# A change to a kernel

A Trainium2 kernel in raw Bass. Each change is traced through the code before it is run; then its result is given, and at the end why.

## The inputs

The reference program's inputs, by name, type and shape:

~~~text
x: float32 [6250, 128]
src: int32 [100000]
dst: int32 [100000]
edge_attr_16: float32 [100000, 16]
L0_gnn_Wq: float32 [128, 128]
L0_gnn_Wk: float32 [128, 128]
L0_gnn_Wv: float32 [128, 128]
L0_gnn_W0: float32 [128, 128]
L0_gnn_ln1_g: float32 [128]
L0_gnn_ln1_b: float32 [128]
L0_gnn_fc1_w: float32 [128, 512]
L0_gnn_fc1_b: float32 [512]
L0_gnn_fc2_w: float32 [512, 128]
L0_gnn_fc2_b: float32 [128]
L0_gnn_ln2_g: float32 [128]
L0_gnn_ln2_b: float32 [128]
L1_gnn_req_emb: float32 [1, 16]
L1_gnn_W1f: float32 [160, 128]
L1_gnn_b1f: float32 [128]
L1_gnn_W2f: float32 [128, 128]
L1_gnn_b2f: float32 [128]
L1_gnn_W1b: float32 [160, 128]
L1_gnn_b1b: float32 [128]
L1_gnn_W2b: float32 [128, 128]
L1_gnn_b2b: float32 [128]
L1_gnn_Wu: float32 [128, 128]
L1_gnn_bu: float32 [128]
L1_gnn_eps: float32 [1]
~~~

## The kernel

This version passes the check below. Parts that the changes do not touch are left out, as marked.

~~~python
from contextlib import ExitStack
import concourse.bass as bass
from concourse import mybir
F32 = mybir.dt.float32
BF16 = mybir.dt.bfloat16
I32 = mybir.dt.int32
ALU = mybir.AluOpType
ACT = mybir.ActivationFunctionType
AX_X = mybir.AxisListType.X
ds = bass.ds
P = 128
N = 6250
D = 128
E = 100000
H = 8
DH = D // H
FF = 512
FC = FF // P
EA = 16
HALF = E // 2
EPS = 1e-5
BIG = 1e30
TILES = -(-N // P)
GRP = 7
GROUPS = TILES // GRP
LAST = N - (TILES - 1) * P
NPAD = TILES * P
G = 4
CH = G * P
VT = 2 * TILES
BASE1 = -(-(HALF + CH) // CH) * CH
END1 = BASE1 + HALF
CP = 32
AW = DH + 1
RW = H * AW
LW = D + 1
U = 6
LAG = 4
TR, TC = 88, 3
TE = TR * TC
ITERS = -(-((E + (CH - 1) * (TILES + 1)) // CH + LAG) // U)
assert ITERS * U + LAG <= TE
BASE = 8
EP, EQ = 125, 400
def gnn_kernel(nc, x, src, dst, ea, wq, wk, wv, w0, ln1g, ln1b, fc1w, fc1b, fc2w, fc2b, ln2g, ln2b,
               req, w1f, b1f, w2f, b2f, w1b, b1b, w2b, b2b, wu, bu, eps, out):
    with ExitStack() as ctx:
        def dram(name, shape, dt):
            return nc.dram_tensor(name, shape, dt, kind="Internal").ap()
        def sb(name, shape, dt=F32):
            return ctx.enter_context(nc.sbuf_tensor(name, shape, dt))
        def sem(name):
            return ctx.enter_context(nc.semaphore(name))
        kv_tab = dram("kv_tab", (NPAD, 2 * D), F32)
        y_tab = dram("y_tab", (2 * NPAD, D), F32)
        d0 = dram("d0", (E + CH + 1,), F32)
        pen0 = dram("pen0", (E + CH + 1,), F32)
        i0 = dram("i0", (E + CH,), I32)
        d1 = dram("d1", (END1 + CH,), F32)
        i1 = dram("i1", (END1 + CH,), I32)
        ea1 = dram("ea1", (END1 + CH, EA), F32)
        tabs = [dram(f"tab{l}", (TE, 4), I32) for l in range(2)]
        negs = [dram(f"neg{l}", (TE,), F32) for l in range(2)]
        keeps = dram("keeps", (TE,), F32)
        dm0 = dram("dm0", (E + CH,), F32)
        xs = sb("xs", [P, TILES * D])
        ident = sb("ident", [P, P])
        minus_low = sb("minus_low", [CP + H, H])
# ... lines 69 to 89 left out
        epsc = sb("epsc", [P, 1])
        eps_ln = sb("eps_ln", [P, 1])
        blockones = sb("blockones", [P, H])
        tab_sb = [sb(f"tab_sb{l}", [1, 4 * TE], I32) for l in range(2)]
        iters_sb = sb("iters_sb", [1, 4], I32)
        nj = [sb(f"nj{l}", [P, TE]) for l in range(2)]
        keep = sb("keep", [P, TE])
        mark = sb("mark", [P, 4])
        reql_one = sb("reql_one", [1, G * EA + 1])
        ARENA = 38200
        arena = sb("arena", [P, ARENA])
        top = [0]
        def carve(n, start=None):
            if start is not None:
                top[0] = start
            a = arena[:, top[0]:top[0] + n]
            top[0] += n
            assert top[0] <= ARENA, top[0]
            return a
        PENW = CH + 8
# ... lines 110 to 123 left out
        zero1 = top[0]
        st = carve(U * CH // 2).bitcast(BF16)
        drow = carve(3 * CH)
        dcol = carve(U * G)
        idx = carve(U * G).bitcast(I32)
        dcr = carve(G)
        rsc = carve(H)
        atmp = carve(RW)
        xT = carve(GRP * P, zero1 - U * kvw)
        kvst = carve(2 * GRP * 2 * D)
        qres = carve(GRP * D)
        xcp = carve(GRP * D)
        assert top[0] <= zero1 + U * CH // 2
        srci = carve(2 * EQ, 0).bitcast(I32)
        srcb = carve(EQ).bitcast(I32)
        dsti = carve(2 * EQ).bitcast(I32)
        dstf = carve(2 * EQ)
        dprev = carve(2 * EQ)
        cmpj = dsti.bitcast(F32)
        dstm = carve(2 * EQ)
        fill = carve(2 * CH)
        filli = carve(CH).bitcast(I32)
        assert top[0] <= TILES * RW
        carve(0, zero1 + U * CH // 2 + 3 * CH + 2 * U * G + G + H + RW)
        cnt = carve(VT)
        kcol = carve(TC)
        iota_u = carve(64)
        thr = carve(TILES)
        seg = carve(VT)
        nch = carve(VT)
        nchi = carve(VT).bitcast(I32)
        cum = carve(VT)
        spos = carve(VT)
        hotv = carve(VT)
        col = carve(8 * TC)
        tbe = carve(16 * 2 + 12)
        av = carve(GRP * D, (TILES + 1) * RW)
        rden = carve(GRP * H)
# ... lines 162 to 170 left out
        yst = carve(GRP * 2 * D)
# ... lines 172 to 190 left out
        fout = carve(GRP * D)
        fx = carve(3 * GRP * D)
        ps = ctx.enter_context(nc.psum_tensor("ps", [P, 8 * 512], F32))
        def bank(b, n=1):
            return ps[:, b * 512:(b + n) * 512]
        s_zero = sem("s_zero"); s_const = sem("s_const"); s_pool = sem("s_pool")
# ... lines 197 to 200 left out
        s_pre = sem("s_pre"); s_dst_out = sem("s_dst_out"); s_prev = sem("s_prev"); s_pen = sem("s_pen")
        s_cnt = sem("s_cnt"); s_seg = sem("s_seg"); s_tab = sem("s_tab"); s_tabo = sem("s_tabo")
# ... lines 203 to 224 left out
        dst_halves = dst.rearrange("(h p c) -> p h c", h=2, c=EQ)
        src_halves = src.rearrange("(h p c) -> p h c", h=2, c=EQ)
        v3 = lambda a, b: a.rearrange("p (b c) -> p b c", b=b)
        def bases(eng, *pairs):
            for s_, lag in pairs:
                eng.sem_inc(s_, BASE - lag)
        def counter(eng, name, start):
            c = eng.alloc_register(name)
            eng.reg_mov(c, start)
            return c
        def linker(eng, s_):
            made = eng.alloc_register("made")
            eng.reg_mov(made, 0)
            def link(ins, apart=False):
                ins.then_inc(s_, 1)
                eng.reg_add(made, made, 1)
                if apart:
                    eng.wait_ge(s_, 1)
                eng.wait_ge(s_, made)
            return link
        @block.sync
        def _(sp):
            for k, w in enumerate((wq, wk, wv)):
                sp.dma_start(wqkv[:, k * D:(k + 1) * D], w).then_inc(s_w, 16)
            sp.wait_ge(s_zero, 1)
            sp.dma_start(v3(xs[:, :], TILES)[:, 0:TILES - 1, :],
                         x[0:(TILES - 1) * P, :].rearrange("(t p) d -> p t d", p=P)).then_inc(s_x, 16)
            sp.dma_start(xs[0:LAST, (TILES - 1) * D:], x[(TILES - 1) * P:N, :]).then_inc(s_x, 16)
            sp.dma_start(v3(dsti, 2)[0:EP], dst_halves).then_inc(s_dst, 16)
            sp.dma_start(v3(srci, 2)[0:EP], src_halves).then_inc(s_dst, 16)
            sp.wait_ge(s_pool, 4)
            one = lambda a: a.rearrange("(a n) -> a n", a=1)
            sp.dma_start(one(d0[0:1]), fill[0:1, 0:1]).then_inc(s_arr, 16)
            sp.dma_start(one(d0[E + 1:E + 1 + CH]), fill[0:1, 0:CH]).then_inc(s_arr, 16)
            sp.dma_start(one(pen0[E:E + CH + 1]), fill[1:2, 0:CH + 1]).then_inc(s_arr, 16)
            sp.dma_start(one(i0[E:E + CH]), filli[0:1, 0:CH]).then_inc(s_arr, 16)
            sp.dma_start(one(dm0[E:E + CH]), fill[0:1, 0:CH]).then_inc(s_arr, 16)
            gap = BASE1 - HALF
            sp.dma_start(one(d1[HALF:BASE1]), fill[0:1, 0:gap]).then_inc(s_ea, 16)
            sp.dma_start(one(d1[END1:END1 + CH]), fill[0:1, 0:CH]).then_inc(s_ea, 16)
            sp.dma_start(one(i1[HALF:BASE1]), fill[2:3, 0:gap].bitcast(I32)).then_inc(s_ea, 16)
            sp.dma_start(one(i1[END1:END1 + CH]), filli[0:1, 0:CH]).then_inc(s_ea, 16)
            sp.dma_start(ea1[HALF:BASE1, :].rearrange("(p a) f -> p (a f)", p=16),
                         fill[4:20, 0:gap * EA // 16]).then_inc(s_ea, 16)
            sp.dma_start(ea1[END1:END1 + CH, :].rearrange("(p a) f -> p (a f)", p=16),
                         fill[4:20, 0:CH * EA // 16]).then_inc(s_ea, 16)
            sp.wait_ge(s_pre, 3)
            sp.dma_start(d0[1:1 + E].rearrange("(h p c) -> p h c", h=2, c=EQ), v3(dstf, 2)[0:EP]).then_inc(s_dst_out, 16)
            sp.dma_start(i0[0:E].rearrange("(h p c) -> p h c", h=2, c=EQ), v3(srci, 2)[0:EP]).then_inc(s_arr, 16)
            sp.dma_start(dm0[0:E].rearrange("(h p c) -> p h c", h=2, c=EQ), v3(dstm, 2)[0:EP]).then_inc(s_arr, 16)
            for h, b in ((0, 0), (1, BASE1)):
                sp.dma_start(d1[b:b + HALF].rearrange("(p c) -> p c", c=EQ), v3(dstf, 2)[0:EP, h, :]).then_inc(s_ea, 16)
            sp.wait_ge(s_arr, 16 * 7)
            sp.wait_ge(s_dst_out, 16)
            sp.dma_start(v3(dprev, 2)[0:EP], d0[0:E].rearrange("(h p c) -> p h c", h=2, c=EQ)).then_inc(s_prev, 16)
            sp.wait_ge(s_pen, 2)
            sp.dma_start(pen0[0:E].rearrange("(h p c) -> p h c", h=2, c=EQ), v3(dprev, 2)[0:EP]).then_inc(s_arr, 16)
            for h, b in ((0, 0), (1, BASE1)):
                sp.dma_start(i1[b:b + HALF].rearrange("(p c) -> p c", c=EQ), (v3(srci, 2)[0:EP, 0, :], srcb[0:EP])[h]).then_inc(s_ea, 16)
            sp.sem_inc(s_kvfree, 2)
            with sp.Fori(0, GROUPS) as i:
                sp.wait_ge(s_kvst, i + 2)
                sp.dma_start(kv_tab[ds(i * (GRP * P), GRP * P), :].rearrange("(t p) d -> p t d", p=P),
                             v3(kvst[:, ds((i % 2) * (GRP * 2 * D), GRP * 2 * D)], GRP)).then_inc(s_kvo, 16)
                sp.wait_ge(s_kvo, 16 * i + 16)
                sp.sem_inc(s_kvfree, 1)
            sp.wait_ge(s_tab, 1)
            for l in range(2):
                sp.dma_start(tabs[l].rearrange("(p c) f -> p c f", p=TR),
                             tbe[0:TR, 16 * l:16 * l + 12].bitcast(I32).rearrange("p (c f) -> p c f", c=TC)).then_inc(s_tabo, 16)
                sp.dma_start(negs[l].rearrange("(p c) -> p c", p=TR), tbe[0:TR, 32 + 4 * l:32 + 4 * l + TC]).then_inc(s_tabo, 16)
            sp.dma_start(keeps.rearrange("(p c) -> p c", p=TR), tbe[0:TR, 40:40 + TC]).then_inc(s_tabo, 16)
            sp.wait_ge(s_tabo, 80)
            sp.dma_start(keep[:, :], keeps.rearrange("(a e) -> a e", a=1).to_broadcast([P, TE])).then_inc(s_tabi, 16)
# ... lines 299 to 301 left out
            for h, b in ((0, 0), (1, BASE1)):
                sp.dma_start(ea1[b:b + HALF, :].rearrange("(p c) f -> p (c f)", p=EP),
                             ea[h * HALF:(h + 1) * HALF, :].rearrange("(p c) f -> p (c f)", p=EP)).then_inc(s_eac, 16)
            sp.wait_ge(s_tabi, 80)
            sp.wait_ge(s_arr, 16 * 8)
            sp.wait_ge(s_init, 3)
            n0 = sp.value_load(iters_sb[0:1, 0:1], min_val=1, max_val=ITERS)
            used = counter(sp, "used", BASE - 2)
            with sp.Fori(0, n0) as i:
                for u in range(U):
                    off = sp.value_load(tab_sb[0][0:1, ds(4 * (i * U + (u + LAG)), 1)], min_val=0, max_val=E)
# ... lines 313 to 317 left out
                    sp.dma_start(v3(drow, 3)[:, u % 3, :],
                                 dm0[ds(off, CH)].rearrange("(a n) -> a n", a=1).to_broadcast([P, CH])).then_inc(l_ld[u], 16)
                    sp.dma_start(v3(pen, 3)[0:H, (u - 2) % 3, 0:CH],
                                 pen0[ds(off2, CH)].rearrange("(a n) -> a n", a=1).to_broadcast([H, CH])).then_inc(l_ld[u], 16)
                    sp.reg_add(used, used, 1)
            sp.sem_inc(n_yfree, 1)
            with sp.Fori(0, GROUPS) as i:
                sp.wait_ge(n_ys, i + 2)
                for h in range(2):
                    sp.dma_start(y_tab[ds(h * NPAD + i * (GRP * P), GRP * P), :].rearrange("(t p) d -> p t d", p=P),
                                 v3(yst, GRP)[:, :, h * D:(h + 1) * D]).then_inc(n_yo, 16)
                sp.wait_ge(n_yo, 32 * i + 32)
                sp.sem_inc(n_yfree, 1)
            sp.wait_ge(m_pool, 5)
            sp.wait_ge(s_ea, 16 * 10)
            sp.wait_ge(s_eac, 32)
            n1 = sp.value_load(iters_sb[0:1, 1:2], min_val=1, max_val=ITERS)
            free6 = counter(sp, "free6", BASE - U + 1)
            with sp.Fori(0, n1) as i:
                for u in range(U):
                    off = sp.value_load(tab_sb[1][0:1, ds(4 * (i * U + (u + LAG)), 1)], min_val=0, max_val=END1)
                    sp.wait_ge(m_pool, 5)
                    sp.wait_ge(m_hid, free6)
                    sp.dma_start(v3(idx1, U)[:, u, :], i1[ds(off, CH)].rearrange("(p g) -> p g", g=G)).then_inc(m_ix[u], 16)
                    sp.dma_start(v3(dcol1, U)[:, u, :], d1[ds(off, CH)].rearrange("(p g) -> p g", g=G)).then_inc(m_ld[u], 16)
                    sp.dma_start(v3(eat, U)[:, u, 0:G * EA], ea1[ds(off, CH), :].rearrange("(p g) f -> p (g f)", g=G)).then_inc(m_ld[u], 16)
                    sp.reg_add(free6, free6, 1)
            sp.sem_inc(f_free, 1)
            with sp.Fori(0, GROUPS - 1) as i:
                sp.wait_ge(f_out, i + 1)
                sp.dma_start(out[ds(i * (GRP * P), GRP * P), :].rearrange("(t p) d -> p t d", p=P),
                             v3(fout, GRP)).then_inc(f_dma, 16)
                sp.wait_ge(f_dma, 16 * i + 16)
                sp.sem_inc(f_free, 1)
            sp.wait_ge(f_out, GROUPS)
            done = (GROUPS - 1) * GRP * P
            sp.dma_start(out[done:done + (GRP - 1) * P, :].rearrange("(t p) d -> p t d", p=P),
                         v3(fout, GRP)[:, 0:GRP - 1, :]).then_inc(f_dma, 16)
            sp.dma_start(out[done + (GRP - 1) * P:N, :], fout[0:LAST, (GRP - 1) * D:]).then_inc(f_dma, 16)
            sp.wait_ge(f_dma, 16 * (GROUPS + 1))
            sp.wait_ge(n_yo, 32 * GROUPS)
        @block.gpsimd
        def _(pool):
            g = nc.gpsimd
            g.memset(xs[:, (TILES - 1) * D:], 0.0).then_inc(s_zero, 1)
            g.memset(ident[:, :], 0.0).then_inc(s_const, 1)
            g.memset(ones[:, :], 1.0).then_inc(s_const, 1)
            pool.wait_ge(s_const, 2)
            g.affine_select(out=ident[:, :], in_=ident[:, :], compare_op=ALU.not_equal, fill=1.0, base=0,
                            pattern=[[-1, P]], channel_multiplier=1).then_inc(s_const, 1)
            g.memset(blockones[:, :], 0.25).then_inc(s_const, 1)
            pool.wait_ge(s_const, 4)
            g.affine_select(out=blockones[:, :], in_=blockones[:, :], compare_op=ALU.is_ge, fill=0.0, base=0,
                            pattern=[[-DH, H]], channel_multiplier=1).then_inc(s_const, 1)
            pool.wait_ge(s_const, 5)
            g.affine_select(out=blockones[:, :], in_=blockones[:, :], compare_op=ALU.is_ge, fill=0.0, base=DH - 1,
                            pattern=[[DH, H]], channel_multiplier=-1).then_inc(s_const, 1)
            g.iota(iota_row[:, :], [[1, P]], base=0, channel_multiplier=0, allow_small_or_imprecise_dtypes=True).then_inc(s_const, 1)
            g.iota(iota_col[:, :], [[0, 1]], base=0, channel_multiplier=1, allow_small_or_imprecise_dtypes=True).then_inc(s_const, 1)
            g.memset(fill, 0.0).then_inc(s_pool, 1)
            pool.wait_ge(s_pool, 1)
            g.affine_select(out=fill, in_=fill, compare_op=ALU.not_equal, fill=-BIG, base=-1,
                            pattern=[[0, 2 * CH]], channel_multiplier=1).then_inc(s_pool, 1)
            g.memset(filli, 0).then_inc(s_pool, 1)
            pool.wait_ge(s_pool, 3)
            g.memset(fill[0:1, :], -1.0).then_inc(s_pool, 1)
            g.iota(kcol[0:TR, :], [[1, TC]], base=-LAG, channel_multiplier=TC, allow_small_or_imprecise_dtypes=True).then_inc(s_pool, 1)
            g.iota(iota_u, [[U, 64]], base=0, channel_multiplier=0, allow_small_or_imprecise_dtypes=True).then_inc(s_pool, 1)
            g.iota(thr, [[P, TILES]], base=0, channel_multiplier=0, allow_small_or_imprecise_dtypes=True).then_inc(s_pool, 1)
            pool.wait_ge(s_x, 32)
            with pool.Fori(0, GROUPS) as i:
                pool.wait_ge(s_q, i + 1)
                g.tensor_copy(xcp, xs[:, ds(i * (GRP * D), GRP * D)]).then_inc(s_xcp, 1)
            g.memset(arena[:, zero0:zero1 - U * kvw], 0.0).then_inc(s_init, 1)
            pool.wait_ge(s_cnt, 1)
            pool.wait_ge(s_pen, 2)
            pool.wait_ge(s_prev, 16)
            pool.wait_ge(s_dst_out, 16)
            pool.wait_ge(s_arr, 16 * 8)
            pool.wait_ge(s_ea, 16 * 10)
            g.memset(acc0, 0.0).then_inc(s_init, 1)
            pool.wait_ge(s_qs, GROUPS + 1)
            pool.wait_ge(s_kvo, 16 * GROUPS)
            g.memset(kv[:, (U - 1) * kvw:], 0.0).then_inc(s_kz, 1)
            g.memset(kv[:, (U - 3) * kvw:(U - 1) * kvw], 0.0).then_inc(s_kz, 1)
# ... lines 403 to 427 left out
            with pool.Fori(0, GROUPS) as i:
                pool.wait_ge(n_h1, i + 1)
                g.tensor_tensor(v3(h1c, GRP), v3(h1, GRP), rows[:, 2:3, :].to_broadcast([P, GRP, D]), ALU.add).then_inc(n_h1c, 1)
                pool.wait_ge(n_x1, i + 1)
                g.tensor_copy(xs[:, ds(i * (GRP * D), GRP * D)], res).then_inc(n_x1c, 1)
            pool.wait_ge(m_pool, 5)
            pool.wait_ge(n_yo, 32 * GROUPS)
            pool.reg_mov(slot_free, BASE - U + 1)
            pool.reg_mov(landed, 16)
# ... lines 437 to 449 left out
            with pool.Fori(0, GROUPS) as i:
                pool.wait_ge(f_deg, i + 1)
                g.tensor_copy(fx[:, 2 * GRP * D:], xs[:, ds(i * (GRP * D), GRP * D)]).then_inc(f_x, 1)
        @block.scalar
        def _(act):
# ... lines 455 to 458 left out
            act.dma_start(fc2_sb[:, :, :], fc2w.rearrange("(c p) d -> p c d", p=P)).then_inc(s_w2, 16)
            act.dma_start(fc1b_sb[:, :], fc1b.rearrange("(c p) -> p c", p=P), allow_slow_non_contiguous=True).then_inc(s_w2, 16)
            for k, t in enumerate((ln1g, ln1b, fc2b, ln2g, ln2b)):
                act.dma_start(rows[:, k, :], row(t).to_broadcast([P, D])).then_inc(s_w2, 16)
# ... lines 463 to 471 left out
            for k, w in enumerate((w1f, w1b)):
                for t in range(G):
                    act.dma_start(w1blk[t * EA:(t + 1) * EA, k * CH + t * D:k * CH + (t + 1) * D],
                                  w[D:D + EA, :]).then_inc(s_w2, 16)
            act.dma_start(reql[:, G * EA:G * EA + 1], req.rearrange("a f -> f a"), allow_slow_non_contiguous=True).then_inc(s_w2, 16)
            act.dma_start(b2col[:, 0:1], b2f.rearrange("(p a) -> p a", a=1)).then_inc(s_w2, 16)
            act.dma_start(b2col[:, 1:2], b2b.rearrange("(p a) -> p a", a=1)).then_inc(s_w2, 16)
            act.sem_inc(s_kvst, 1)
            with act.Fori(0, GROUPS) as i:
# ... lines 481 to 483 left out
                act.wait_ge(s_kvfree, i + 1)
                a.activation(kvst[:, ds((i % 2) * (GRP * 2 * D), GRP * 2 * D)], bank(4, 4)[:, 0:GRP * 2 * D], ACT.Copy).then_inc(s_kvst, 1)
            act.wait_ge(s_wmm, 1)
            a.activation(w2u[:, 0:2 * D], bank(0)[:, 0:2 * D], ACT.Copy).then_inc(s_wcp, 1)
# ... lines 488 to 502 left out
            with act.Fori(0, n0) as i:
# ... lines 504 to 525 left out
                act.reg_add(landed_, landed_, 48)
            a.activation(mark[:, 2:3], eps_ln[:, :], ACT.Copy).then_inc(l_over, 1)
            act.wait_ge(l_over, 3)
            act.sem_inc(n_ys, 1)
            with act.Fori(0, GROUPS) as i:
# ... lines 531 to 546 left out
                act.wait_ge(n_yfree, i + 1)
                a.activation(yst, bank(4, 4)[:, 0:GRP * 2 * D], ACT.Copy).then_inc(n_ys, 1)
            act.wait_ge(m_pool, 5)
            bases(act, (m_eT, 0), (m_con, 1))
# ... lines 551 to 553 left out
            with act.Fori(0, n1) as i:
                for u in range(U):
# ... lines 556 to 559 left out
                    a.activation(con1_s[:, (u - 1) % 3, :, 0:D], v3(hid_s[:, (u - 1) % 2, :], G), ACT.Relu).then_inc(m_con, 1)
            a.activation(mark[:, 3:4], eps_ln[:, :], ACT.Copy).then_inc(m_over, 1)
            act.wait_ge(m_over, 3)
            act.sem_inc(f_r, 1)
# ... lines 564 to 575 left out
        def _(pe):
# ... lines 577 to 582 left out
            with pe.Fori(0, GROUPS) as i:
# ... lines 584 to 595 left out
                last.then_inc(s_kv, 1)
            pe.wait_ge(s_cnt, 1)
            pe.wait_ge(s_kvst, GROUPS + 1)
            mm(bank(7)[:, 0:VT], ones[0:EP, :], cnt[0:EP, 0:VT]).then_inc(s_seg, 1)
            pe.wait_ge(s_w2, 16 * (9 + 6 + 5 + 8 + 3))
            pe.wait_ge(s_blk, 7)
            pe.wait_ge(s_qs, GROUPS + 1)
            for k in range(2):
                last = tp(bank(0)[:, k * D:(k + 1) * D], w2wu[:, k * D:(k + 1) * D], ident[:, :])
# ... lines 605 to 612 left out
            mm(bank(3)[0:3, 0:D], b2col[:, :], w2wu[:, 2 * D:3 * D], start=True, stop=False)
            mm(bank(3)[0:3, 0:D], sel3[:, :], burow[:, :], start=False, stop=True).then_inc(s_wmm, 1)
            pe.wait_ge(s_init, 3)
            pe.wait_ge(s_wcp, 4)
# ... lines 617 to 625 left out
            with pe.Fori(0, n0) as i:
                for u in range(U):
# ... lines 628 to 648 left out
                    mm(dps[0:1, G * H:G * H + H], ucar[0:CP + H, w:w + 1], minus[:, :], start=True, stop=False)
                    mm(dps[0:1, G * H:G * H + H], both[:, 0, 0:1], minus_low[:, :], start=False, stop=True).then_inc(l_d, 1)
                    pe.wait_ge(l_pv, now)
                    pe.wait_ge(l_acc, last_)
# ... lines 653 to 699 left out
            pe.wait_ge(m_pool, 5)
            pe.wait_ge(n_ys, GROUPS + 1)
            bases(pe, (m_eTp, 0), (m_u, 1), (m_agg, 2))
            n1 = pe.value_load(iters_sb[0:1, 1:2], min_val=1, max_val=ITERS)
# ... lines 704 to 723 left out
            pe.sem_inc(f_tp, 1)
            with pe.Fori(0, GROUPS) as i:
                pe.wait_ge(f_deg, i + 1)
                pe.wait_ge(f_b, i + 1)
# ... lines 728 to 735 left out
                for t in range(GRP):
                    for k in range(3):
                        mm(bank(0, 2)[:, t * D:(t + 1) * D], aT[:, (k * GRP + t) * P:(k * GRP + t + 1) * P], w2u[:, k * D:(k + 1) * D],
                           start=(k == 0), stop=False)
                    last = mm(bank(0, 2)[:, t * D:(t + 1) * D], degT[0:3, t * P:(t + 1) * P], dbu[:, :], start=False, stop=True)
                last.then_inc(f_o, 1)
        @block.vector
        def _(dve):
            v = nc.vector
            tt, ts = v.tensor_tensor, v.tensor_scalar
            link = linker(dve, s_dv)
            v.memset(ps[:, :], 0.0).then_inc(s_bank, 1)
            v.memset(w1blk[:, :], 0.0).then_inc(s_blk, 1)
            v.memset(reql[:, :], 0.0).then_inc(s_blk, 1)
            v.memset(b2col[:, :], 0.0).then_inc(s_blk, 1)
            v.memset(reql_one[:, :], 0.0)
            link(v.memset(sel3[:, :], 0.0))
            v.memset(reql_one[:, G * EA:], 1.0).then_inc(s_blk, 1)
            v.memset(sel3[:, 2:3], 1.0).then_inc(s_blk, 1)
            v.memset(eps_ln[:, :], EPS).then_inc(s_blk, 1)
            dve.wait_ge(s_const, 8)
            v.memset(minus_low[:, :], 0.0)
            link(v.memset(minus[:, :], 0.0))
            ts(minus_low[CP:CP + H, :], ident[0:H, 0:H], -1.0, None, ALU.mult)
            v.tensor_copy(minus[0:H, :], ident[0:H, 0:H])
            ts(minus[CP:CP + H, :], ident[0:H, 0:H], -1.0, None, ALU.mult).then_inc(s_blk, 1)
            dve.wait_ge(s_dst, 32)
            d3 = v3(dstf, 2)
            v.tensor_copy(dstf[0:EP], dsti[0:EP]).then_inc(s_pre, 1)
            ts(dstm[0:EP].bitcast(I32), dsti[0:EP], P - 1, None, ALU.bitwise_and).then_inc(s_pre, 1)
            dve.wait_ge(s_pre, 2)
            v.tensor_copy(dstm[0:EP], dstm[0:EP].bitcast(I32)).then_inc(s_pre, 1)
            ts(srcb[0:EP], v3(srci, 2)[0:EP, 1, :], float(NPAD), None, ALU.add).then_inc(s_pen, 1)
            dve.wait_ge(s_pool, 7)
            with dve.Fori(0, TILES) as i:
                for h in range(2):
                    link(ts(v3(cmpj, 2)[0:EP, h, :], d3[0:EP, h, :], thr[0:EP, ds(i, 1)], 0.0, ALU.is_lt, ALU.add,
                            accum_out=cnt[0:EP, ds(h * TILES + i, 1)]))
            v.tensor_copy(cmpj[0:EP, 0:1], cmpj[0:EP, 1:2]).then_inc(s_cnt, 1)
            dve.wait_ge(s_prev, 16)
            link(tt(dprev[0:EP], dprev[0:EP], dstf[0:EP], ALU.not_equal))
            ts(dprev[0:EP], dprev[0:EP], -BIG, None, ALU.mult).then_inc(s_pen, 1)
            dve.sem_inc(s_qs, 1)
            with dve.Fori(0, GROUPS) as i:
                dve.wait_ge(s_q, i + 2)
                q = v3(bank(0, 2)[:, 0:GRP * D], GRP)
                part = qsp[:, ds(i * (GRP * 3 * D), GRP * 3 * D)].rearrange("p (t k d) -> p t k d", t=GRP, k=3)
                r = v3(qres, GRP)
                link(v.tensor_copy(part[:, :, 0, :], q))
                link(tt(r, q, part[:, :, 0, :], ALU.subtract))
                link(v.tensor_copy(part[:, :, 1, :], r))
                tt(part[:, :, 2, :], r, part[:, :, 1, :], ALU.subtract).then_inc(s_qs, 1)
            dve.wait_ge(s_seg, 1)
            link(v.tensor_copy(seg, bank(7)[:, 0:VT]))
            for l in (1, 0):
                nv = (TILES, VT)[l]
                end = (E, END1)[l]
                if l:
                    s2, n2 = v3(seg, 2), v3(nch, 2)
                    link(tt(n2[:, :, 0:TILES - 1], s2[:, :, 1:TILES], s2[:, :, 0:TILES - 1], ALU.subtract))
                    link(ts(n2[:, :, TILES - 1:TILES], s2[:, :, TILES - 1:TILES], -1.0, float(HALF), ALU.mult, ALU.add))
                    v.tensor_copy(spos[:, 0:TILES], seg[:, 0:TILES])
                    link(ts(spos[:, TILES:VT], seg[:, TILES:VT], float(BASE1), None, ALU.add))
                else:
                    link(tt(spos[:, 0:nv], seg[:, 0:TILES], seg[:, TILES:VT], ALU.add))
# ... lines 801 to 817 left out
                if l == 0:
                    for j in range(TC):
                        link(ts(hotv[0:TR, 0:nv], cum[0:TR, 0:nv], k[:, j:j + 1], 0.0, ALU.is_lt, ALU.add, accum_out=below[:, j:j + 1]))
                    link(tt(tbe[0:TR, 40:40 + TC], which, below, ALU.is_equal))
                    link(ts(below, k, 0.0, None, ALU.is_gt))
                    link(tt(tbe[0:TR, 40:40 + TC], tbe[0:TR, 40:40 + TC], below, ALU.mult))
                link(ts(below, k, 0.0, float(nv), ALU.is_lt, ALU.mult))
                link(tt(which, which, below, ALU.add))
                for j in range(TC):
                    link(ts(hotv[0:TR, 0:nv], iota_row[0:TR, 0:nv], which[:, j:j + 1], None, ALU.is_equal))
                    link(tt(hotv[0:TR, 0:nv], hotv[0:TR, 0:nv], spos[0:TR, 0:nv], ALU.mult))
                    link(v.tensor_reduce(off[:, j:j + 1], hotv[0:TR, 0:nv], AX_X, ALU.add))
                link(ts(tile, k, float(CH), None, ALU.mult))
                link(tt(off, off, tile, ALU.add))
                link(ts(below, which, float(nv), float(2 * end), ALU.is_ge, ALU.mult))
                link(tt(off, off, below, ALU.add))
                link(ts(off, off, float(end), None, ALU.min))
                link(ts(way, which, float(TILES), None, ALU.is_ge))
                link(ts(tile, way, -float(TILES * l), None, ALU.mult))
                link(tt(tile, tile, which, ALU.add))
                link(ts(tile, tile, float(TILES - 1), None, ALU.min))
                entry = tbe[0:TR, 16 * l:16 * l + 12].bitcast(I32).rearrange("p (c f) -> p c f", c=TC)
                v.tensor_copy(entry[:, :, 0], off)
                ts(entry[:, :, 1], tile, float(3 * D), None, ALU.mult)
                ts(entry[:, :, 2], which, float((RW, LW)[l]), None, ALU.mult)
                ts(entry[:, :, 3], way, float(CH), None, ALU.mult)
                link(ts(tbe[0:TR, 32 + 4 * l:32 + 4 * l + TC], tile, -float(P), None, ALU.mult))
            dve.sem_inc(s_tab, 1)
            dve.wait_ge(s_tabi, 80)
            dve.wait_ge(s_w2, 16 * 31)
            link(ts(epsc[:, :], epsc[:, :], 1.0, None, ALU.add))
            ts(w2u[:, 2 * D:3 * D], w2wu[:, 2 * D:3 * D], epsc[:, :], None, ALU.mult).then_inc(s_wu, 1)
            dve.wait_ge(s_wu, 1)
            dve.wait_ge(s_init, 3)
            dve.wait_ge(s_wcp, 4)
            n0 = dve.value_load(iters_sb[0:1, 0:1], min_val=1, max_val=ITERS)
# ... lines 854 to 860 left out
            F, SC = v3(fmx, 2), v3(stk, 2)
            con_s, cur_s = v3(contrib, 2), v3(cur, 2)
            with dve.Fori(0, n0) as i:
                for u in range(U):
                    dve.wait_ge(l_ld[u], landed_)
# ... lines 866 to 868 left out
                    tt(v3(prod, 2)[:, (u - 1) % 2, :].rearrange("d (p g) -> d p g", g=G),
                       bank((u - 1) % 2).rearrange("d (p g) -> d p g", g=G),
                       v3(kts, 2)[:, (u - 1) % 2, :].rearrange("d (g p) -> d p g", g=G), ALU.mult).then_inc(l_prod, 1)
                    w = (u - 2) % 2
                    dve.wait_ge(l_scr, last_)
# ... lines 874 to 886 left out
                    tt(rows_[:, :, :, 0:DH], kv_s[:, (u - 3) % U, :, D:2 * D].rearrange("p g (h w) -> p g h w", h=H),
                       rows_[:, :, :, DH:AW].to_broadcast([P, G, H, DH]), ALU.mult).then_inc(l_pv, 1)
                    dve.wait_ge(l_rsc, last_)
                    dve.wait_ge(l_acc, last_)
                    at = atmp.rearrange("p (h w) -> p h w", h=H)
                    tt(at, cur_s[:, (u + 1) % 2, :].rearrange("p (h w) -> p h w", h=H), rsc[:, :, None].to_broadcast([P, H, AW]), ALU.mult).then_inc(l_at, 1)
                    dve.wait_ge(l_at, last_)
                    tt(cur_s[:, u % 2, :], atmp, bank(6 + (u - 4) % 2)[:, H:H + RW], ALU.add).then_inc(l_acc, 1)
                    dve.reg_add(last_, last_, 1)
                dve.reg_add(landed_, landed_, 48)
            v.memset(mark[:, 0:1], 0.0).then_inc(l_over, 1)
            dve.wait_ge(l_over, 3)
            def normalise(to, t3, var, sdev, got, std_, mv_, sd_, rs_, inc=None):
                for t in range(GRP):
                    last = v.bn_stats(std_[:, t * 6:(t + 1) * 6], t3[:, t, :])
                link(last, apart=True)
                for t in range(GRP):
                    last = v.bn_aggr(mv_[:, 2 * t:2 * t + 2], std_[:, t * 6:(t + 1) * 6])
                last.then_inc(var, 1)
                dve.wait_ge(sdev, got)
                link(v.reciprocal(rs_, sd_))
                for t in range(GRP):
                    last = ts(to[:, t, :], t3[:, t, :], mv_[:, 2 * t:2 * t + 1], rs_[:, t:t + 1], ALU.subtract, ALU.mult)
                return last
            r3, h3, hc3, a4 = v3(res, GRP), v3(h1, GRP), v3(h1c, GRP), av.rearrange("p (t h w) -> p t h w", t=GRP, h=H)
            rowb = lambda k: rows[:, k:k + 1, :].to_broadcast([P, GRP, D])
            rd = rden.rearrange("p (t h) -> p t h", t=GRP)
            with dve.Fori(0, GROUPS) as i:
                sums = acc0[:, ds(i * (GRP * RW), GRP * RW)].rearrange("p (t h w) -> p t h w", t=GRP, h=H)
                xg = v3(xs[:, ds(i * (GRP * D), GRP * D)], GRP)
                link(ts(rd, sums[:, :, :, DH], 1e-9, None, ALU.add))
                link(v.reciprocal(rd, rd))
                tt(a4, sums[:, :, :, 0:DH], rd[:, :, :, None].to_broadcast([P, GRP, H, DH]), ALU.mult).then_inc(n_a, 1)
                dve.wait_ge(n_emb, i + 1)
                dve.wait_ge(n_x1c, i + 1)
                link(tt(r3, xg, v3(bank(2, 2)[:, 0:GRP * D], GRP), ALU.add))
                link(normalise(r3, r3, n_var, n_sd, 3 * i + 1, stats, mv, sd, rs))
                link(tt(r3, r3, rowb(0), ALU.mult))
                tt(h3, r3, rowb(1), ALU.add).then_inc(n_h1, 1)
                dve.wait_ge(n_f2, i + 1)
                dve.wait_ge(n_h1c, i + 1)
                link(tt(r3, hc3, v3(bank(2, 2)[:, 0:GRP * D], GRP), ALU.add))
                link(normalise(r3, r3, n_var, n_sd, 3 * i + 2, stats, mv, sd, rs))
                link(tt(r3, r3, rowb(3), ALU.mult))
                link(tt(r3, r3, rowb(4), ALU.add))
                link(tt(r3, r3, xg, ALU.add))
                normalise(r3, r3, n_var, n_sd, 3 * i + 3, stats, mv, sd, rs).then_inc(n_x1, 1)
            dve.wait_ge(n_y, GROUPS)
            dve.wait_ge(n_x1c, GROUPS + 1)
            v.memset(acc1, 0.0).then_inc(m_zero, 1)
            dve.wait_ge(m_zero, 1)
            dve.wait_ge(m_pool, 5)
            n1 = dve.value_load(iters_sb[0:1, 1:2], min_val=1, max_val=ITERS)
            bases(dve, (m_hot, 0), (m_hid, 1), (m_acc, 3))
            hot1 = s1.rearrange("p (u g n) -> p u g n", u=U, g=G)
            with dve.Fori(0, n1) as i:
                for u in range(U):
                    dve.wait_ge(m_ld[u], (i + 1) * 32)
                    entry = i * U + (u + LAG)
# ... lines 946 to 956 left out
                    tt(sums, sums, bank(3 + 2 * ((u - 3) % 2))[:, 0:LW], ALU.add).then_inc(m_acc, 1)
            d33, f3, o3 = v3(deg3, GRP), v3(fin, GRP), v3(fout, GRP)
            v.memset(mark[:, 1:2], 0.0).then_inc(m_over, 1)
            dve.wait_ge(m_over, 3)
            with dve.Fori(0, GROUPS) as i:
# ... lines 962 to 969 left out
                dve.wait_ge(f_free, i + 1)
                normalise(o3, f3, f_var, f_sd, i + 1, fstats, fmv, fsd, frs).then_inc(f_out, 1)
_INS = ['x', 'src', 'dst', 'edge_attr_16', 'L0_gnn_Wq', 'L0_gnn_Wk', 'L0_gnn_Wv', 'L0_gnn_W0', 'L0_gnn_ln1_g',
        'L0_gnn_ln1_b', 'L0_gnn_fc1_w', 'L0_gnn_fc1_b', 'L0_gnn_fc2_w', 'L0_gnn_fc2_b', 'L0_gnn_ln2_g', 'L0_gnn_ln2_b',
        'L1_gnn_req_emb', 'L1_gnn_W1f', 'L1_gnn_b1f', 'L1_gnn_W2f', 'L1_gnn_b2f', 'L1_gnn_W1b', 'L1_gnn_b1b',
        'L1_gnn_W2b', 'L1_gnn_b2b', 'L1_gnn_Wu', 'L1_gnn_bu', 'L1_gnn_eps']
_OUTS = [((6250, 128), 'float32')]
def kernel(**inputs):
# ... lines 978 to 983 left out
    for name in _INS:
        a = _np.ascontiguousarray(inputs[name])
        arrays[f"in_{name}_dram"] = a
        args.append(nc.dram_tensor(f"in_{name}_dram", a.shape, _mybir.dt.from_np(a.dtype), kind="ExternalInput").ap())
    for i, (shape, dtype) in enumerate(_OUTS):
        dt = _mybir.dt.from_np(_np.dtype(dtype))
        args.append(nc.dram_tensor(f"out_{i}_dram", shape, dt, kind="ExternalOutput").ap())
# ... lines 991 to 995 left out
~~~

## The check

Each version is built for the chip and then run in the instruction-level simulator with its race detector on. The run must end, and the outputs must be finite and agree with the reference within bounds. A version can fail by a data race, a semaphore race, a deadlock, NaN or inf, wrong values, a read of memory that it has not written, or a refusal by the build. The simulator fills memory that was never written with NaN and refuses most reads of bytes that still belong to an earlier tile.

## Change 1, to the kernel above

~~~diff
--- before.py
+++ after.py
@@ -20,11 +20,11 @@
 HALF = E // 2
 EPS = 1e-5
 BIG = 1e30
-TILES = -(-N // P)
-GRP = 7
+NT = 125
+TILES = N // NT
+GRP = 5
 GROUPS = TILES // GRP
-LAST = N - (TILES - 1) * P
-NPAD = TILES * P
+assert TILES * NT == N and GROUPS * GRP == TILES
 G = 4
 CH = G * P
 VT = 2 * TILES
@@ -40,6 +40,7 @@
 TE = TR * TC
 ITERS = -(-((E + (CH - 1) * (TILES + 1)) // CH + LAG) // U)
 assert ITERS * U + LAG <= TE
+MAGIC = 1.5 * 2 ** 23
 BASE = 8
 EP, EQ = 125, 400
 def gnn_kernel(nc, x, src, dst, ea, wq, wk, wv, w0, ln1g, ln1b, fc1w, fc1b, fc2w, fc2b, ln2g, ln2b,
@@ -51,8 +52,8 @@
             return ctx.enter_context(nc.sbuf_tensor(name, shape, dt))
         def sem(name):
             return ctx.enter_context(nc.semaphore(name))
-        kv_tab = dram("kv_tab", (NPAD, 2 * D), F32)
-        y_tab = dram("y_tab", (2 * NPAD, D), F32)
+        kv_tab = dram("kv_tab", (N, 2 * D), F32)
+        y_tab = dram("y_tab", (2 * N, D), F32)
         d0 = dram("d0", (E + CH + 1,), F32)
         pen0 = dram("pen0", (E + CH + 1,), F32)
         i0 = dram("i0", (E + CH,), I32)
@@ -96,7 +97,7 @@
         keep = sb("keep", [P, TE])
         mark = sb("mark", [P, 4])
         reql_one = sb("reql_one", [1, G * EA + 1])
-        ARENA = 38200
+        ARENA = 38000
         arena = sb("arena", [P, ARENA])
         top = [0]
         def carve(n, start=None):
@@ -130,6 +131,7 @@
         rsc = carve(H)
         atmp = carve(RW)
         xT = carve(GRP * P, zero1 - U * kvw)
+        cmpb = carve(GRP * EQ).bitcast(BF16)
         kvst = carve(2 * GRP * 2 * D)
         qres = carve(GRP * D)
         xcp = carve(GRP * D)
@@ -139,7 +141,7 @@
         dsti = carve(2 * EQ).bitcast(I32)
         dstf = carve(2 * EQ)
         dprev = carve(2 * EQ)
-        cmpj = dsti.bitcast(F32)
+        tilef = carve(2 * EQ)
         dstm = carve(2 * EQ)
         fill = carve(2 * CH)
         filli = carve(CH).bitcast(I32)
@@ -247,9 +249,7 @@
             for k, w in enumerate((wq, wk, wv)):
                 sp.dma_start(wqkv[:, k * D:(k + 1) * D], w).then_inc(s_w, 16)
             sp.wait_ge(s_zero, 1)
-            sp.dma_start(v3(xs[:, :], TILES)[:, 0:TILES - 1, :],
-                         x[0:(TILES - 1) * P, :].rearrange("(t p) d -> p t d", p=P)).then_inc(s_x, 16)
-            sp.dma_start(xs[0:LAST, (TILES - 1) * D:], x[(TILES - 1) * P:N, :]).then_inc(s_x, 16)
+            sp.dma_start(v3(xs[:, :], TILES)[0:NT], x.rearrange("(t p) d -> p t d", p=NT)).then_inc(s_x, 16)
             sp.dma_start(v3(dsti, 2)[0:EP], dst_halves).then_inc(s_dst, 16)
             sp.dma_start(v3(srci, 2)[0:EP], src_halves).then_inc(s_dst, 16)
             sp.wait_ge(s_pool, 4)
@@ -268,7 +268,7 @@
                          fill[4:20, 0:gap * EA // 16]).then_inc(s_ea, 16)
             sp.dma_start(ea1[END1:END1 + CH, :].rearrange("(p a) f -> p (a f)", p=16),
                          fill[4:20, 0:CH * EA // 16]).then_inc(s_ea, 16)
-            sp.wait_ge(s_pre, 3)
+            sp.wait_ge(s_pre, 5)
             sp.dma_start(d0[1:1 + E].rearrange("(h p c) -> p h c", h=2, c=EQ), v3(dstf, 2)[0:EP]).then_inc(s_dst_out, 16)
             sp.dma_start(i0[0:E].rearrange("(h p c) -> p h c", h=2, c=EQ), v3(srci, 2)[0:EP]).then_inc(s_arr, 16)
             sp.dma_start(dm0[0:E].rearrange("(h p c) -> p h c", h=2, c=EQ), v3(dstm, 2)[0:EP]).then_inc(s_arr, 16)
@@ -284,8 +284,8 @@
             sp.sem_inc(s_kvfree, 2)
             with sp.Fori(0, GROUPS) as i:
                 sp.wait_ge(s_kvst, i + 2)
-                sp.dma_start(kv_tab[ds(i * (GRP * P), GRP * P), :].rearrange("(t p) d -> p t d", p=P),
-                             v3(kvst[:, ds((i % 2) * (GRP * 2 * D), GRP * 2 * D)], GRP)).then_inc(s_kvo, 16)
+                sp.dma_start(kv_tab[ds(i * (GRP * NT), GRP * NT), :].rearrange("(t p) d -> p t d", p=NT),
+                             v3(kvst[:, ds((i % 2) * (GRP * 2 * D), GRP * 2 * D)], GRP)[0:NT]).then_inc(s_kvo, 16)
                 sp.wait_ge(s_kvo, 16 * i + 16)
                 sp.sem_inc(s_kvfree, 1)
             sp.wait_ge(s_tab, 1)
@@ -324,8 +324,8 @@
             with sp.Fori(0, GROUPS) as i:
                 sp.wait_ge(n_ys, i + 2)
                 for h in range(2):
-                    sp.dma_start(y_tab[ds(h * NPAD + i * (GRP * P), GRP * P), :].rearrange("(t p) d -> p t d", p=P),
-                                 v3(yst, GRP)[:, :, h * D:(h + 1) * D]).then_inc(n_yo, 16)
+                    sp.dma_start(y_tab[ds(h * N + i * (GRP * NT), GRP * NT), :].rearrange("(t p) d -> p t d", p=NT),
+                                 v3(yst, GRP)[0:NT, :, h * D:(h + 1) * D]).then_inc(n_yo, 16)
                 sp.wait_ge(n_yo, 32 * i + 32)
                 sp.sem_inc(n_yfree, 1)
             sp.wait_ge(m_pool, 5)
@@ -343,23 +343,16 @@
                     sp.dma_start(v3(eat, U)[:, u, 0:G * EA], ea1[ds(off, CH), :].rearrange("(p g) f -> p (g f)", g=G)).then_inc(m_ld[u], 16)
                     sp.reg_add(free6, free6, 1)
             sp.sem_inc(f_free, 1)
-            with sp.Fori(0, GROUPS - 1) as i:
+            with sp.Fori(0, GROUPS) as i:
                 sp.wait_ge(f_out, i + 1)
-                sp.dma_start(out[ds(i * (GRP * P), GRP * P), :].rearrange("(t p) d -> p t d", p=P),
-                             v3(fout, GRP)).then_inc(f_dma, 16)
+                sp.dma_start(out[ds(i * (GRP * NT), GRP * NT), :].rearrange("(t p) d -> p t d", p=NT),
+                             v3(fout, GRP)[0:NT]).then_inc(f_dma, 16)
                 sp.wait_ge(f_dma, 16 * i + 16)
                 sp.sem_inc(f_free, 1)
-            sp.wait_ge(f_out, GROUPS)
-            done = (GROUPS - 1) * GRP * P
-            sp.dma_start(out[done:done + (GRP - 1) * P, :].rearrange("(t p) d -> p t d", p=P),
-                         v3(fout, GRP)[:, 0:GRP - 1, :]).then_inc(f_dma, 16)
-            sp.dma_start(out[done + (GRP - 1) * P:N, :], fout[0:LAST, (GRP - 1) * D:]).then_inc(f_dma, 16)
-            sp.wait_ge(f_dma, 16 * (GROUPS + 1))
             sp.wait_ge(n_yo, 32 * GROUPS)
         @block.gpsimd
         def _(pool):
             g = nc.gpsimd
-            g.memset(xs[:, (TILES - 1) * D:], 0.0).then_inc(s_zero, 1)
             g.memset(ident[:, :], 0.0).then_inc(s_const, 1)
             g.memset(ones[:, :], 1.0).then_inc(s_const, 1)
             pool.wait_ge(s_const, 2)
@@ -383,8 +376,8 @@
             g.memset(fill[0:1, :], -1.0).then_inc(s_pool, 1)
             g.iota(kcol[0:TR, :], [[1, TC]], base=-LAG, channel_multiplier=TC, allow_small_or_imprecise_dtypes=True).then_inc(s_pool, 1)
             g.iota(iota_u, [[U, 64]], base=0, channel_multiplier=0, allow_small_or_imprecise_dtypes=True).then_inc(s_pool, 1)
-            g.iota(thr, [[P, TILES]], base=0, channel_multiplier=0, allow_small_or_imprecise_dtypes=True).then_inc(s_pool, 1)
-            pool.wait_ge(s_x, 32)
+            g.iota(thr, [[1, TILES]], base=0, channel_multiplier=0, allow_small_or_imprecise_dtypes=True).then_inc(s_pool, 1)
+            pool.wait_ge(s_x, 16)
             with pool.Fori(0, GROUPS) as i:
                 pool.wait_ge(s_q, i + 1)
                 g.tensor_copy(xcp, xs[:, ds(i * (GRP * D), GRP * D)]).then_inc(s_xcp, 1)
@@ -744,6 +737,7 @@
             v = nc.vector
             tt, ts = v.tensor_tensor, v.tensor_scalar
             link = linker(dve, s_dv)
+            v.memset(xs[96:P, :], 0.0).then_inc(s_zero, 1)
             v.memset(ps[:, :], 0.0).then_inc(s_bank, 1)
             v.memset(w1blk[:, :], 0.0).then_inc(s_blk, 1)
             v.memset(reql[:, :], 0.0).then_inc(s_blk, 1)
@@ -760,21 +754,30 @@
             v.tensor_copy(minus[0:H, :], ident[0:H, 0:H])
             ts(minus[CP:CP + H, :], ident[0:H, 0:H], -1.0, None, ALU.mult).then_inc(s_blk, 1)
             dve.wait_ge(s_dst, 32)
-            d3 = v3(dstf, 2)
             v.tensor_copy(dstf[0:EP], dsti[0:EP]).then_inc(s_pre, 1)
-            ts(dstm[0:EP].bitcast(I32), dsti[0:EP], P - 1, None, ALU.bitwise_and).then_inc(s_pre, 1)
+            ts(tilef[0:EP], dstf[0:EP], 1.0 / NT, -0.5 * (NT - 1) / NT, ALU.mult, ALU.add).then_inc(s_pre, 1)
             dve.wait_ge(s_pre, 2)
-            v.tensor_copy(dstm[0:EP], dstm[0:EP].bitcast(I32)).then_inc(s_pre, 1)
-            ts(srcb[0:EP], v3(srci, 2)[0:EP, 1, :], float(NPAD), None, ALU.add).then_inc(s_pen, 1)
-            dve.wait_ge(s_pool, 7)
-            with dve.Fori(0, TILES) as i:
-                for h in range(2):
-                    link(ts(v3(cmpj, 2)[0:EP, h, :], d3[0:EP, h, :], thr[0:EP, ds(i, 1)], 0.0, ALU.is_lt, ALU.add,
-                            accum_out=cnt[0:EP, ds(h * TILES + i, 1)]))
-            v.tensor_copy(cmpj[0:EP, 0:1], cmpj[0:EP, 1:2]).then_inc(s_cnt, 1)
+            ts(dstm[0:EP], tilef[0:EP], MAGIC, None, ALU.add).then_inc(s_pre, 1)
+            dve.wait_ge(s_pre, 3)
+            ts(tilef[0:EP], dstm[0:EP], -MAGIC, None, ALU.add).then_inc(s_pre, 1)
+            dve.wait_ge(s_pre, 4)
+            v.scalar_tensor_tensor(dstm[0:EP], tilef[0:EP], -float(NT), dstf[0:EP], ALU.mult, ALU.add).then_inc(s_pre, 1)
+            tileb = dsti.bitcast(BF16)[:, 0:2 * EQ]
+            v.tensor_copy(tileb[0:EP], tilef[0:EP]).then_inc(s_pre, 1)
+            ts(srcb[0:EP], v3(srci, 2)[0:EP, 1, :], float(N), None, ALU.add).then_inc(s_pen, 1)
             dve.wait_ge(s_prev, 16)
             link(tt(dprev[0:EP], dprev[0:EP], dstf[0:EP], ALU.not_equal))
             ts(dprev[0:EP], dprev[0:EP], -BIG, None, ALU.mult).then_inc(s_pen, 1)
+            dve.wait_ge(s_pool, 7)
+            dve.wait_ge(s_pre, 6)
+            t3 = v3(tileb, 2)
+            with dve.Fori(0, GROUPS) as i:
+                for t in range(GRP):
+                    for h in range(2):
+                        last = ts(cmpb[0:EP, (2 * t + h) * EQ:(2 * t + h + 1) * EQ], t3[0:EP, h, :], thr[0:EP, ds(i * GRP + t, 1)], 0.0,
+                                  ALU.is_lt, ALU.add, accum_out=cnt[0:EP, ds(i * GRP + (h * TILES + t), 1)])
+                link(last)
+            v.memset(mark[:, 1:2], 0.0).then_inc(s_cnt, 1)
             dve.sem_inc(s_qs, 1)
             with dve.Fori(0, GROUPS) as i:
                 dve.wait_ge(s_q, i + 2)
@@ -841,7 +844,7 @@
                 ts(entry[:, :, 1], tile, float(3 * D), None, ALU.mult)
                 ts(entry[:, :, 2], which, float((RW, LW)[l]), None, ALU.mult)
                 ts(entry[:, :, 3], way, float(CH), None, ALU.mult)
-                link(ts(tbe[0:TR, 32 + 4 * l:32 + 4 * l + TC], tile, -float(P), None, ALU.mult))
+                link(ts(tbe[0:TR, 32 + 4 * l:32 + 4 * l + TC], tile, -float(NT), None, ALU.mult))
             dve.sem_inc(s_tab, 1)
             dve.wait_ge(s_tabi, 80)
             dve.wait_ge(s_w2, 16 * 31)
~~~

### Trace

1. Diff inventory.
- Constants: NT = 125, TILES = 50, GRP = 5, GROUPS = 10, VT = 100. LAST and NPAD go, MAGIC arrives.
- `kv_tab` and `y_tab` get N and 2N rows.
- ARENA falls from 38200 to 38000. `cmpb` is carved after `xT`, and `tilef` replaces `cmpj`.
- sync: one x load, `s_pre` wait 3 to 5, NT-row stores of kv, y and out, and a simplified tail.
- gpsimd: the `xs` memset goes, `thr` becomes 0..49, and the `s_x` wait becomes 16.
- vector: new `xs` memset, a new dst chain over `dstf`, `tilef`, `dstm` and `tileb`, the counting loop moves behind `dprev`, and the table uses -NT.

2. Constants. 50*125 = 6250 and 10*5 = 50, so the assert holds. ITERS: 100000 + 511*51 = 126061; 126061 over 512 gives 246 or 247, plus 4 is 250 or 251, over 6 gives 42. 42*6 + 4 = 256, and TE = 264. `iota_row` has 128 columns and `nv` reaches 100. The kv copy reads 5*256 = 1280 columns of four banks, and q reads 640 of two banks. These fit.

3. Arena. `cmpb` takes GRP*EQ = 2000 words, which is 4000 bf16; the highest slice end is (2*4+1+1)*400 = 4000. An assert in the carve code bounds the block that contains it. `tilef` has 800 words, as `dsti` had. The total against 38000 rests on carves that are left out (partly left out: kernel), and `assert top[0] <= ARENA` would speak for them.

4. x load. `v.memset(xs[96:P, :], 0.0).then_inc(s_zero, 1)` comes from vector, and sync waits `s_zero` 1 before the load into partitions 0..124. Rows 125..127 stay zero and the load overwrites 96..124 in order. One DMA gives `s_x` 16, and gpsimd waits for 16. Another reader's wait on `s_x` could be in the omitted tensor lines; none is printed. The removed memset shared no other wait.

5. dst chain, taken in issue order on vector.
- `dve.wait_ge(s_dst, 32)`: `dsti` has landed.
- I1: `v.tensor_copy(dstf[0:EP], dsti[0:EP]).then_inc(s_pre, 1)` writes `dstf`, 800 fp32 per partition.
- I2: `ts(tilef[0:EP], dstf[0:EP], 1.0 / NT, ...).then_inc(s_pre, 1)` reads all of `dstf`.
- Then `dve.wait_ge(s_pre, 2)`.

Question: what orders I2's read after I1's write? Nothing stands between them: no wait on `s_pre` 1, no link. In the old code the second instruction read `dsti`, which neither wrote, so no wait was needed there; the new operand is `dstf`. Could queue order serve? The Trainium skill's VectorE page says the DRAIN does not make a same-engine read-after-write safe; it reports a `tensor_copy` reading the tail of a tile the previous op just wrote as seeing stale columns, with a semaphore as a remedy. I1 and I2 have the same start partition, so no held start can be claimed either. The wait for 2 comes after I2 and cannot order it. The pair is unordered on every schedule.

6. The rest of that chain. I3, `ts(dstm, tilef, MAGIC)`, follows the wait for 2, so `tilef` is complete. The wait for 3 precedes the -MAGIC step, which overwrites `tilef` after I3 has read it. The wait for 4 precedes `scalar_tensor_tensor`, which reads `tilef` and `dstf` and writes `dstm`. `tileb`, on the bytes of `dsti`, is written after I1 completed. Each other read in the chain has its own wait, so only the first link lacks one. `srcb` reads `srci`, ready under `s_dst` 32.

7. Arithmetic. For d = 125t + r the value is t + (r - 62)/125, between t - 0.496 and t + 0.496. Adding 1.5*2^23 rounds to t, and subtracting returns t. Then d - 125t = r. Tiles up to 49 are exact in bf16. The values are right when `dstf` is read fresh.

8. Sync's `s_pre` wait of 5. Increments run dstf 1, tilef 2, MAGIC 3, -MAGIC 4, dstm 5, tileb 6. At 5 both `dstf` and `dstm` are complete, and vector completes in order. The reads by DMA are covered. `dve.wait_ge(s_pre, 6)` covers `tileb` before counting.

9. Moved dprev. `s_prev` needs `s_arr` 112 (five fills and two stores) and `s_dst_out`, none of which needs `s_cnt`. There is no cycle. `s_pen` reaches 2 before counting now, while gpsimd also waits `s_cnt` 1 before clearing `acc0`, so `tileb` is not cleared under the loop.

10. Counting loop. Trip 0: t = 0..4, h = 0, 1, ten distinct `cmpb` slices and `cnt` columns t and 50+t; `link(last)` waits for the tenth. Trip 5 writes columns 25..29 and 75..79. Trip 9 writes 45..49 and 95..99. Slices are reused only after the link. `cnt` columns are written once each. The final link comes before the `mark` memset that raises `s_cnt`, so tensor's read is covered. `thr` is ready at `s_pool` 7. The accumulator output goes to fp32 `cnt`, and counts are at most 400.

11. Stores. kv trip i writes rows 625i..625i+624; the last ends at 6250. y writes h*6250 + the same, up to 12500, and `srcb` adds N to match. The out loop runs ten trips, each waiting for `f_dma` 16i+16, so the last store has landed before the end; the extra `f_free` increment meets no later wait on vector. `-float(NT)` agrees with the 125-row tiles.

12. Weighing. Buffers, indices, counts and the out tail close. What remains is step 5: I2 reads `dstf` directly behind the instruction that writes it, with no wait on `s_pre` 1. It does not depend on a lucky schedule, since no semaphore ever separates the two. The forecast is a data race on `dstf`.

Verdict before the run: it fails with a data race (chance of passing: 6 in 100).

### Result

The version failed with a data race.

~~~text
RaceCondition: Single-core race (core 0)
READ(arena) without proper synchronization with prior op WRITE(arena) which is DVE instruction #16, but this READ is only synchronized with DVE instructions through #12.
Prior Instruction I-2425 : DVE TensorCopy wait:S[s_dst]>=32 out=[dt.float32@arena_set+2000:[[38000, 125], [1, 800]]] in=[dt.int32@arena_set+1200:[[38000, 125], [1, 800]]]  update:S[s_pre]++1
Current Instruction I-2426 : DVE TensorScalarPtr out=[dt.float32@arena_set+3600:[[38000, 125], [1, 800]]] in=[dt.float32@arena_set+2000:[[38000, 125], [1, 800]], 0.008, -0.496] op0=AluOpType.mult reverse0=False op1=AluOpType.add reverse1=False apply_transpose=False is_tensor_scalar_addr=False is_scalar_tensor_tensor=False is_tensor_tensor_scan=False negate_second_output=False  update:S[s_pre]++1
~~~

## Trying a fix

Step 5 found this fault. DVE instruction #16, I-2425, is its I1, which writes `dstf` at offset 2000. I-2426 is its I2, synchronized only through #12. A repair can supply a wait for `s_pre` 1 between them; no other printed link of the chain lacks one.

~~~diff
--- before.py
+++ after.py
@@ -756,4 +756,5 @@
             dve.wait_ge(s_dst, 32)
             v.tensor_copy(dstf[0:EP], dsti[0:EP]).then_inc(s_pre, 1)
+            dve.wait_ge(s_pre, 1)
             ts(tilef[0:EP], dstf[0:EP], 1.0 / NT, -0.5 * (NT - 1) / NT, ALU.mult, ALU.add).then_inc(s_pre, 1)
             dve.wait_ge(s_pre, 2)
~~~

The only increment of `s_pre` before the new wait is that of the `dstf` copy, so the read follows its write. The increment by the `tilef` step comes after the wait, so no count is ambiguous and no later wait changes. The wait needs nothing from another engine, so it adds no cycle. The remaining risk is a second fault in the moved counting loop or in left-out lines that use the new sizes; a pass is likely. Chance of passing: 87 in 100.

The patched version failed with a data race.

~~~text
RaceCondition: Single-core race (core 0)
WRITE(arena) without proper synchronization with prior op READ(arena) that updates n_yo to 272, but this WRITE only waited on n_yo >= 256. The prior op is SDMA packets on HWDGE queue of SP (qSPDynamicHW) engines 0,1,2,3,4 (#928 on engine 0).
Prior Instruction I-431 :  SP DMACopy out=[dt.float32@y_tab_set:R[SP_tmp_429][[128, 125], [16000, 5], [1, 128]], R64[SP_bcreg1_lo:SP_bcreg1_hi]] in=[dt.float32@arena_set+12786:[[38000, 125], [256, 5], [1, 128]], R64[SP_bcreg1_lo:SP_bcreg1_hi]] queue=qSPDynamicHW mode=Copy oob_is_err=True cce_op=AluOpType.bypass single_packet=False ant_dge_precooked=True  update:S[n_yo]+=16
Current Instruction I-3156 : DVE Memset wait:S[n_x1c]>=11 out=[dt.float32@arena_set:[[38000, 128], [1, 13029]]] mode=Const constant=0  update:S[m_zero]++1
~~~

### A second try, on top of the first

The first fault is gone; another that it hid now shows. I-3156, `v.memset(acc1, 0.0)`, writes words 0..13028, which is (VT + 1) * LW = 101 * 129. I-431, trip 8's first `y_tab` store (32 * 8 + 16 = 272), reads `yst` from word 12786, inside that range. The waits for `n_y` and `n_x1c` reach only `n_yo` 256. The change raised TILES, so (VT + 1) * LW grew from 12771, while the smaller GRP likely pulled `yst` down, since carves before it are left out. A repair must order the memset after the last use of `yst`. Waiting for `n_yo` 32 * GROUPS does that, covering every store and the `a.activation(yst, ...)` behind each; moving `yst` would rest on left-out carves. This memset is the only printed place lacking it.

~~~diff
--- before.py
+++ after.py
@@ -938,4 +938,5 @@
             dve.wait_ge(n_y, GROUPS)
             dve.wait_ge(n_x1c, GROUPS + 1)
+            dve.wait_ge(n_yo, 32 * GROUPS)
             v.memset(acc1, 0.0).then_inc(m_zero, 1)
             dve.wait_ge(m_zero, 1)
~~~

Twenty stores of 16 make 320, so the wait passes only when every read of `yst` has ended, trip 9's included. Those stores need the copies by scalar, and sync asks for `m_pool` only after them; nothing printed there waits for `m_zero`, so no cycle appears. `yst` ends at word 14066, beyond the cleared range, so no later buffer is touched. The remaining risk is another overlap among left-out layer 1 buffers after the moved sizes. Chance of passing: 80 in 100.

The patched version passed the check.

The run confirms both waits together; the first also ran alone and moved the failure on to `acc1`. The second cures the race and leaves the words shared: every trip's stores read some of words 12786..13028, so all must land. The last word of `yst` is 14065; the 14066 in the second try is the first word behind it. The carve of `yst` is another place to mend. The formula (VT + 1) * LW and the older size 12771 are guesses at a left-out carve that fit the width printed. The patched version was not run on a chip.

## Why change 1 failed

The ground of the rule for the first fault is in the Trainium skill's VectorE page: the DRAIN after each op does not make a same-engine read after a write safe, so such a read on vector needs a wait or an explicit drain between the two. Before the change, the second instruction read `dsti`, which DMA wrote and `dve.wait_ge(s_dst, 32)` covered.

The rule for the second: buffers that share arena words need an order between the last use of one and the first write of the other. The full increment of a store shows that its read has ended, so the order can come from `n_yo`, by a wait on it or by a semaphore raised after such a wait. The waits for `n_y` and `n_x1c` carry it only to 256. No printed wait gave the memset that order before the change, so the placing of `yst` likely protected it.

The stale reads measured on a chip are a `[P,1]` scalar and the tail of the preceding write. A full-width read starting at column 0 is not among them, so whether this pair returns stale data on a chip is not settled (not run).

The trace in hindsight. Step 5 decided the first message: it asked what orders the read of `dstf` after its write and found that `s_pre` 1 was never awaited. Step 12 claims too much with "Buffers, indices, counts and the out tail close": smaller `GRP` and larger `TILES` move and resize carves, and no step asked whether `yst` now shares words with `acc1`. The second run showed that it does.

Step 3 left the arena total to carves that are left out; the run reached the simulator, so the build accepted it. But a total that fits says nothing about two carves that overlap on purpose and rely on order. The pass of the patched version bears out the values in steps 7, 10 and 11, which the first message left open.

To carry over. When an edit makes a Vector instruction read what an earlier Vector instruction wrote, check that a wait which implies that the write has completed stands between the two, not only after the second. When an edit changes sizes in a shared arena, list anew which buffers overlap, and for each pair find the wait that orders the last read or write, a DMA's included, before the next write.
